# A change to a kernel

A Trainium2 kernel in raw Bass. Each change is traced through the code before it is run; then its result is given, and at the end why.

## The inputs

From the reference program:

~~~python
kernel_name = 'mk_hybrid_d1_jaxref_r4_7a97df'
~~~

The reference program's inputs, by name, type and shape:

~~~text
L0_attn_a_x: float32 [8, 512, 256]
L0_attn_a_c_attn_w: float32 [768, 256]
L0_attn_a_c_attn_b: float32 [768]
L0_attn_a_q2l_w: float32 [32, 16]
L0_attn_a_q2l_b: float32 [32]
L0_attn_a_kv2l_w: float32 [32, 16]
L0_attn_a_kv2l_b: float32 [32]
L0_attn_a_l2o_w: float32 [16, 32]
L0_attn_a_l2o_b: float32 [16]
L0_attn_a_wqk_w: float32 [32, 32]
L0_attn_a_wqk_b: float32 [32]
L0_attn_a_cproj_w: float32 [256, 256]
L0_attn_a_cproj_b: float32 [256]
L0_attn_b_gamma: float32 [256]
L0_attn_b_beta: float32 [256]
L0_attn_b_in_w: float32 [256, 1024]
L0_attn_b_conv_w: float32 [512, 4]
L0_attn_b_conv_b: float32 [512]
L0_attn_b_xproj_w: float32 [512, 96]
L0_attn_b_dt_w: float32 [64, 512]
L0_attn_b_dt_b: float32 [512]
L0_attn_b_A_log: float32 [512, 16]
L0_attn_b_D_skip: float32 [512]
L0_attn_b_conv_w_b: float32 [512, 4]
L0_attn_b_conv_b_b: float32 [512]
L0_attn_b_xproj_w_b: float32 [512, 96]
L0_attn_b_dt_w_b: float32 [64, 512]
L0_attn_b_dt_b_b: float32 [512]
L0_attn_b_A_log_b: float32 [512, 16]
L0_attn_b_D_skip_b: float32 [512]
L0_attn_b_merge_w: float32 [1024, 512]
L0_attn_b_out_w: float32 [512, 256]
L0_ffn_w_gate: float32 [704, 256]
L0_ffn_w_up: float32 [704, 256]
L0_ffn_w_down: float32 [256, 704]
~~~

## The kernel

This version passes the check below. Parts that the changes do not touch are left out, as marked.

~~~python
from contextlib import ExitStack
import numpy as np
import concourse.bass as bass
from concourse import mybir
from concourse.alu_op_type import AluOpType as ALU
ACT = mybir.ActivationFunctionType
AX = mybir.AxisListType
F32 = mybir.dt.float32
BF16 = mybir.dt.bfloat16
I32 = mybir.dt.int32
P = 128
B, T, C = 8, 512, 256
TT = T // P
CK = C // P
H, HD, L = 16, 16, 32
# ... lines 16 to 18 left out
FT = (F + P - 1) // P
FR = F - (FT - 1) * P
FH = F // 2
BLK = 16
DI, DS, DC, DR = 512, 16, 4, 64
DT = DI // P
PAD = DC - 1
# ... lines 26 to 58 stand in the diff
            return ctx.enter_context(nc.sbuf_tensor("sb_" + name, shape, dt))
        def sem(name):
            return ctx.enter_context(nc.semaphore(name))
# ... lines 62 to 68 stand in the diff
        w_lat = [[sb(f"w_lat{w}{r}", [P, CK, HL]) for r in range(2)] for w in range(2)]
        b_lat = sb("b_lat", [P, 2 * 2 * MT])
# ... lines 71 to 82 left out
        w_dt = sb("w_dt", [DR, 2, DI])
        b_dt = sb("b_dt", [P, 2, DT])
        neg_a = sb("neg_a", [P, 2, DT, DS])
        d_skip = sb("d_skip", [P, 2, DT])
# ... lines 87 to 89 left out
        xin = sb("xin", [P, TT, C])
        x = sb("x", [P, TT, C])
        xh = sb("xh", [P, TT, C])
        xT = sb("xT", [P, CK, T])
# ... lines 94 to 96 left out
        ve, rstd, minus_half = sb("ve", [P, TT]), sb("rstd", [P, TT]), sb("minus_half", [P, TT])
        minus_one = sb("minus_one", [P, 1])
# ... lines 99 to 105 stand in the diff
            if start is not None:
                place[0] = start
            n = int(np.prod(shape))
            a = place[0]
            place[0] += n
            assert place[0] <= ARENA, place[0]
            v = arena[0:rows, a:a + n]
            if len(shape) == 2:
                v = v.rearrange("p (a b) -> p a b", b=shape[1])
            if len(shape) == 3:
                v = v.rearrange("p (a b c) -> p a b c", b=shape[1], c=shape[2])
            return v
# ... lines 118 to 130 left out
        sg = area(2, F)
        hh = area(F)
        hq = area(2, F)
# ... lines 134 to 157 stand in the diff
        qk17, bq17 = area(2, 2 * L, rows=17), area(3 * H, rows=17)
        kv2l_a, l2oT, mt17 = area(17, rows=L), area(HD, rows=L), area(HD, rows=17)
        lob = area(HD, rows=1)
# ... lines 161 to 166 stand in the diff
        G = Steps(sem("gpsimd_steps"), known.get("G", {}))
        def col(ap, n):
# ... lines 169 to 175 stand in the diff
            (bq17[HD:HD + 1], d["c_ones"][:, 0:3 * H]),
            (kv2l_a[:, 0:HD], d["kv2l_w"]), (kv2l_a[:, HD:HD + 1], d["kv2l_b"].rearrange("(a b) -> a b", b=1)),
# ... lines 178 to 215 left out
            return rows_gu[:, i * F:i * F + F] if i < 2 * CK else rows_d[:, (i - 2 * CK) * F:(i - 2 * CK) * F + F]
        def spread(scales, i, n):
# ... lines 218 to 223 stand in the diff
            return 6 + t % 2 if t < TT - 1 else 4
# ... lines 225 to 228 left out
        def _(sp):
            sp.sem_inc(s_out, 1)
            sp.wait_ge(V.sem, V.at(0, "cleared"))
# ... lines 232 to 246 stand in the diff
            def chain(b=0):
                v.wait_ge(V.sem, V.now(b))
            def quantize(b, *jobs):
                def own():
                    v.wait_ge(V.sem, V.now(b) - (len(jobs) - 1))
# ... lines 252 to 255 left out
                for src, n, i, _ in jobs:
                    own()
                    v.tensor_scalar(q_s[:, i, 0:n // BLK], q_amax[:, i, 0:n // BLK], 1.0 / 6.0, 1e-12,
                                    ALU.mult, ALU.max).then_inc(V.sem, V.mark())
# ... lines 260 to 286 left out
            def measure(src, b, i, part):
                lo, hi = 2 * part, 2 * part + 2
                chain(b)
                for t in range(lo, hi):
                    v.bn_stats(stats[:, t], src[:, t]).then_inc(V.sem, V.mark())
                chain(b)
                v.tensor_tensor(halves[:, 0, lo:hi], stats[:, lo:hi, 1], stats[:, lo:hi, 4], ALU.add
                                ).then_inc(V.sem, V.mark())
                v.tensor_tensor(halves[:, 1, lo:hi], stats[:, lo:hi, 1], stats[:, lo:hi, 4], ALU.subtract
                                ).then_inc(V.sem, V.mark())
                v.tensor_tensor(halves[:, 2, lo:hi], stats[:, lo:hi, 2], stats[:, lo:hi, 5], ALU.add
                                ).then_inc(V.sem, V.mark())
                chain(b)
                v.tensor_scalar(mean[:, lo:hi], halves[:, 0, lo:hi], 0.5, None, ALU.mult).then_inc(V.sem, V.mark())
                v.scalar_tensor_tensor(halves[:, 3, lo:hi], halves[:, 1, lo:hi], 0.25, halves[:, 1, lo:hi],
                                       ALU.mult, ALU.mult).then_inc(V.sem, V.mark())
                v.tensor_scalar(halves[:, 4, lo:hi], halves[:, 2, lo:hi], 1.0 / C, EPS, ALU.mult, ALU.add
                                ).then_inc(V.sem, V.mark())
                chain(b)
                v.tensor_tensor(ve[:, lo:hi], halves[:, 3, lo:hi], halves[:, 4, lo:hi], ALU.add
                                ).then_inc(V.sem, V.mark("var", i, part))
            def normalize(src, dst, b, i, part):
                v.wait_ge(G.sem, G.at(b, "rstd", i, part))
                for t in range(2 * part, 2 * part + 2):
                    v.tensor_scalar(dst[:, t], src[:, t], mean[:, t:t + 1], rstd[:, t:t + 1],
                                    ALU.subtract, ALU.mult).then_inc(V.sem, V.mark("normed", i, t))
# ... lines 313 to 317 left out
            def ffn(b, f, meanwhile, after):
                def add(t):
                    v.wait_ge(E.sem, E.at(b, "down", f, t))
                    v.tensor_tensor(x[:, t], x[:, t], psum[:, 6, 0:C], ALU.add
                                    ).then_inc(V.sem, V.mark("ffn_out", f, t))
                layernorm(x, ffn_rows[f], b, 1 if f == 0 else 4, 1)
                for t in range(TT):
# ... lines 325 to 333 left out
                    if t + 2 < TT:
                        v.wait_ge(G.sem, G.at(b, "xq", f, t))
# ... lines 336 to 345 left out
            v.memset(w_proj[:, :, :], 0.0).then_inc(V.sem, V.mark())
# ... lines 347 to 352 stand in the diff
            v.tensor_copy(mt17, psum[0:17, 0, 0:HD]).then_inc(V.sem, V.mark("mt17"))
            for i in range(3 * CK):
                if i >= 2:
                    v.wait_ge(G.sem, G.at(0, "wq", i - 2))
                quantize(0, (weight_rows(i), F, i % 2, ("wq", i)))
            v.wait_ge(s_xin, 16)
            for part in range(2):
# ... lines 360 to 367 stand in the diff
                    v.wait_ge(E.sem, E.start(b) if j < 2 else E.at(b, "lat_ps", j))
                    if j >= 2:
                        v.wait_ge(G.sem, G.at(b, "lat", j - 2))
                    v.scalar_tensor_tensor(cs[:, j % 2], psum[:, bank], b_lat[:, (2 * w) * MT + m:(2 * w) * MT + m + 1],
                                           cos[:, :], ALU.add, ALU.mult).then_inc(V.sem, V.mark())
                    v.scalar_tensor_tensor(sn[:, j % 2], psum[:, bank + 1],
                                           b_lat[:, (2 * w + 1) * MT + m:(2 * w + 1) * MT + m + 1],
                                           sin[:, :], ALU.add, ALU.mult).then_inc(V.sem, V.mark("rope", j))
# ... lines 376 to 424 left out
                v.memset(xs[:, :, 0:PAD], 0.0).then_inc(V.sem, V.mark())
                v.memset(xs[:, :, PAD + T:TP], 0.0).then_inc(V.sem, V.mark("padded"))
                chain(b)
                for s in range(2):
                    turns = [(k, 2 * pair + i) for pair in range(DT // 2) for k in range(1, DC) for i in range(2)]
                    for k, m in turns:
# ... lines 431 to 433 left out
                        else:
                            v.wait_ge(V.sem, V.now(b) - 1)
# ... lines 436 to 539 stand in the diff
                    v.tensor_tensor(half[:, j], half[:, j], psum[:, 4 + j % 2], ALU.add).then_inc(V.sem, V.mark("whole", j))
                    chain(b)
                    v.tensor_tensor(yg[:, j], zs[:, j], half[:, j], ALU.mult).then_inc(V.sem, V.mark("yg", j))
                def mixed_in(t):
                    v.wait_ge(G.sem, G.at(b, "residual"))
# ... lines 545 to 554 left out
        def _(g):
            def power(b, i, part):
                w = slice(2 * part, 2 * part + 2)
                g.wait_ge(V.sem, V.at(b, "var", i, part))
                nc.gpsimd.tensor_tensor(rstd[:, w], ve[:, w], minus_half[:, w], ALU.pow
                                        ).then_inc(G.sem, G.mark("rstd", i, part))
            def scale(b, dst, n, i, *name):
                g.wait_ge(V.sem, V.at(b, "grid", *name))
                nc.gpsimd.tensor_tensor(by_block(dst), by_block(qn[i]), spread(q_s, i, n), ALU.mult
                                        ).then_inc(G.sem, G.mark(*name))
            def ffn(b, f):
# ... lines 566 to 570 left out
                for t in range(TT):
# ... lines 572 to 574 left out
                    if t + 2 < TT:
                        scale(b, xq[:, t + 2], C, 2 + t % 2, "xq", f, t + 2)
            for i in range(3 * CK):
# ... lines 578 to 585 stand in the diff
                    g.wait_ge(V.sem, V.at(b, "rope", j))
                    nc.gpsimd.tensor_tensor(lat[w][:, m], cs[:, j % 2], sn[:, j % 2], ALU.add
                                            ).then_inc(G.sem, G.mark("lat", j))
                    nc.gpsimd.memset(qf[:, j * qh:j * qh + qh], 0.0).then_inc(G.sem, G.mark("qf_zero", j))
                nc.gpsimd.memset(beside, 0.0).then_inc(G.sem, G.mark("val_zero"))
                ffn(b, 0)
                for part in range(2):
                    power(b, 2, part)
# ... lines 594 to 617 stand in the diff
            def copy(dst, src, *name):
                nc.scalar.activation(dst, src, ACT.Copy).then_inc(A.sem, A.mark(*name))
# ... lines 620 to 623 left out
            def ffn(b, f):
# ... lines 625 to 629 left out
                for t in range(TT + 1):
# ... lines 631 to 636 left out
                    if t >= 1:
# ... lines 638 to 641 left out
                        copy(hqT[:, q % 2, 0:4], psum[:, 4].rearrange("p (a b) -> p a b", b=P))
                        copy(hqT[:, q % 2, 4], psum[:, 5, 0:P])
# ... lines 644 to 656 stand in the diff
                for r in range(2):
                    for k in range(CK):
                        copy(w_lat[w][r][:, k], psum[:, (1 + 4 * w + 2 * r + k) % 8], "w_lat")
# ... lines 660 to 665 left out
            for k in range(CK):
                for c in range(3):
                    n = min(T, 2 * F - c * T)
                    copy(w_gu[:, k, c * T:c * T + n], psum[:, 3 * k + c, 0:n], "w_gu", k, c)
            a.wait_ge(E.sem, E.at(0, "w_down"))
            for c in range(FT):
# ... lines 672 to 679 stand in the diff
                    for r in range(4):
                        o = L * r
                        nc.scalar.activation(qf[o:o + L, 4 * m + r], psum[o:o + L, m % 2], ACT.Identity,
                                             bias=b_qk[o:o + L, 0:1], scale=SCALE).then_inc(A.sem, A.mark("qf", m))
                for t in range(TT):
                    a.wait_ge(E.sem, E.at(b, "val_ps", t))
                    if t == 0:
                        a.wait_ge(G.sem, G.at(b, "val_zero"))
# ... lines 688 to 695 left out
                for i in range(TT * H // 2):
# ... lines 697 to 701 left out
                    for e in range(2):
                        c = t * H + 2 * g2 + e
                        nc.scalar.activation(pr[:, i % 2, e, 0:kl], psum[:, 2 * (i % 2) + e, 0:kl], ACT.Exp,
                                             bias=nmax[:, c:c + 1], accum_out=esum[:, c:c + 1]
# ... lines 706 to 710 left out
                for k in range(CK):
                    a.wait_ge(E.sem, E.at(b, "hT_ps", k))
                    nc.scalar.activation(xT[:, k], psum[:, k], ACT.Identity, bias=beta[:, k:k + 1],
                                         scale=gamma[:, k:k + 1]).then_inc(A.sem, A.mark("hT", k))
                a.wait_ge(V.sem, V.at(b, "padded"))
                def first_tap(s, m):
                    o = 0 if s == 0 else 2 * PAD
                    nc.scalar.activation(xc[s][:, m], xs[:, m, o:o + T], ACT.Identity, bias=b_conv[:, s, m:m + 1],
                                         scale=w_conv[:, s, m, 0:1]).then_inc(A.sem, A.mark("tap", s, m))
# ... lines 720 to 729 left out
                def silu_conv(s):
                    for m in range(DT):
                        a.wait_ge(V.sem, V.at(b, "conv", s, m))
                        nc.scalar.activation(xc[s][:, m], xc[s][:, m], ACT.Silu).then_inc(A.sem, A.mark("xc", s, m))
# ... lines 734 to 739 left out
                silu_z(2)
# ... lines 741 to 798 stand in the diff
            def accumulate(dst, pairs, *name):
                for i, (lhs, rhs) in enumerate(pairs):
                    mm = pe.matmul(dst, lhs, rhs, start=(i == 0), stop=(i == len(pairs) - 1))
                if name:
                    mm.then_inc(E.sem, E.mark(*name))
            def turn(dst, src, *name):
                mm = pe.transpose(dst, src, ident[0:src.shape[0], 0:src.shape[0]])
                if name:
                    mm.then_inc(E.sem, E.mark(*name))
            def turn_rows(b, which, k):
                if k >= 1:
                    pe.wait_ge(A.sem, A.at(b, "xT", which, k - 1))
# ... lines 811 to 821 left out
            def ffn(b, f, turn_first):
# ... lines 823 to 842 left out
                gate_up(0)
# ... lines 844 to 850 stand in the diff
                            latents(b, j, ("next_lat_ps", j), xT_ready=("xT", "next", CK - 1))
                    pe.wait_ge(G.sem, G.at(b, "hq", f, t))
                    if t >= 1:
                        pe.wait_ge(A.sem, A.at(b, "hqT_sb", f, t - 1))
                    for c in range(FT):
                        M = P if c < FT - 1 else FR
                        turn(psum[0:M, 4 + c // 4, (c % 4) * P:(c % 4) * P + P], hq[:, t % 2, c * P:c * P + M],
# ... lines 858 to 864 stand in the diff
                        pe.wait_ge(V.sem, V.at(b, "ffn_out", f, t - 1))
                    rows = [P] * (FT - 1) + [FR]
                    accumulate(psum[:, 6, 0:C],
# ... lines 868 to 901 left out
            pe.wait_ge(G.sem, G.at(0, "wq", 3 * CK - 1))
# ... lines 903 to 910 left out
            accumulate(psum[0:17, 7, 0:1], [(e16[:, :], ones[:, 0:1])], "set_up")
            pe.wait_ge(V.sem, V.at(0, "normed", "first", TT - 1))
            for k in range(CK):
# ... lines 914 to 921 stand in the diff
                        if 2 <= j < 2 * MT:
# ... lines 923 to 925 left out
                    if m >= 1:
                        q = m - 1
                        pe.wait_ge(G.sem, G.at(b, "lat", 2 * q))
# ... lines 929 to 937 left out
                def score(i):
# ... lines 939 to 945 left out
                    for e in range(2):
# ... lines 947 to 950 left out
                        mm = pe.matmul(dst[:, t * P:kl], identb[:, :], maskb[:, :], start=False, stop=True)
                    mm.then_inc(E.sem, E.mark("score", i))
                def mix(t, g4):
# ... lines 954 to 957 left out
                    for k in range(t + 1):
                        for r in range(4):
                            h = 4 * g4 + r
                            mm = pe.matmul(psum[L * r:L * r + L, 6 + t % 2, g4 * P:g4 * P + P],
# ... lines 962 to 1008 left out
                for m in range(DT):
                    accumulate(psum[:, 2 + m], [(w_in[:, k, m * P:m * P + P], xT[:, k]) for k in range(CK)], "xs_ps", m)
# ... lines 1011 to 1060 stand in the diff
                    accumulate(psum[:, 4 + j % 2],
                               [(w_merge[:, k, j * P:j * P + P], ycat[:, k]) for k in range(DT, 2 * DT)], "merged", j)
                pe.wait_ge(V.sem, V.at(b, "yg", DT - 1))
# ... lines 1064 to 1070 left out
        return {"V": V.table(), "A": A.table(), "E": E.table(), "G": G.table()}
def constants():
    bf16 = mybir.dt.np(BF16)
# ... lines 1074 to 1089 stand in the diff
def kernel(**inputs):
    import concourse.bacc as bacc
# ... lines 1092 to 1098 left out
    known = {}
    for _ in range(2):
# ... lines 1101 to 1104 left out
        known = hybrid_block(nc, known, d, out)
    result = run_bass_kernel_spmd(nc, [{"in_" + n: a for n, a in data.items()}], core_ids=[0])
    return result.results[0]["out_x"]
~~~

## The check

Each version is built for the chip and then run in the instruction-level simulator with its race detector on. The run must end, and the outputs must be finite and agree with the reference within bounds. A version can fail by a data race, a semaphore race, a deadlock, NaN or inf, wrong values, a read of memory that it has not written, or a refusal by the build. The simulator fills memory that was never written with NaN and refuses most reads of bytes that still belong to an earlier tile.

## Change 1, to the kernel above

~~~diff
--- before.py
+++ after.py
@@ -26,33 +26,36 @@
 TP = T + 2 * PAD
 XD = DR + 2 * DS
 EPS = 1e-5
-LATE_START, LATE_END = (2, 8), (6, 12)
-NORM_AT = (2, 6)
+NP, NQ = 2 * DT, DS // 2
+SLOTS = 4
+NORM_AT = ((5, 2), (6, 2))
 SCALE = float(L) ** -0.5
 NEG = -1e30
 MAGIC = 1.5 * 2.0 ** 22
 EXPONENT = 0x7F800000
+LEAST, MOST = -1e-22, 1e25
 TIE = 1.0 + 2.0 ** -22
 class Steps:
     def __init__(self, sem, known):
         self.sem, self.known = sem, known
-        self.n = self.before = 0
+        self.n = self.b = 0
         self.names = {}
     def mark(self, *name):
         self.n += 1
         if name:
-            self.names[name] = self.n
+            self.names[(self.b,) + name] = self.n
         return 1
-    def loop(self):
-        self.before = self.n
+    def batch(self, b):
+        self.b = b
+        self.names[(b, "start")] = self.n
     def at(self, b, *name):
-        return b * self.known.get("per", 1) + self.known.get(name, 1)
+        return self.known.get((b,) + name, 1)
     def start(self, b):
-        return b * self.known.get("per", 1) + self.known.get("before", 1)
+        return self.known.get((b, "start"), 1)
     def now(self, b=0):
-        return b * self.known.get("per", 1) + self.n
+        return self.n
     def table(self):
-        return {**self.names, "per": self.n - self.before, "before": self.before}
+        return self.names
 def hybrid_block(nc, known, d, out):
     with ExitStack() as ctx:
         def sb(name, shape, dt=F32):
@@ -62,7 +65,6 @@
         ident = sb("ident", [P, P])
         identb = sb("identb", [P, P], BF16)
         maskb = sb("maskb", [P, P], BF16)
-        sel = sb("sel", [96, 2 * DS, P], BF16)
         cos, sin = sb("cos", [P, T]), sb("sin", [P, T])
         ones = sb("ones", [1, P])
         e16 = sb("e16", [1, 17])
@@ -99,7 +101,7 @@
         nmax, esum, einv = sb("nmax", [P, TT * H]), sb("esum", [P, TT * H]), sb("einv", [P, TT * H])
         NB = F // BLK
         q_amax, q_s, q_r = sb("q_amax", [P, 4, NB]), sb("q_s", [P, 4, NB]), sb("q_r", [P, 4, NB])
-        ARENA = 24800
+        ARENA = 25700
         arena = sb("arena", [P, ARENA])
         place = [0]
         def area(*shape, start=None, rows=P):
@@ -134,24 +136,16 @@
         hqT = area(2, FT, P)
         ffn_rows, ffn_xT = [xh, area(TT, C)], [xT, area(CK, T)]
         xs = area(DT, TP, start=0)
-        dt = [area(DT, T), xs.rearrange("p a b -> p (a b)")[:, 0:DT * T].rearrange("p (a b) -> p a b", b=T)]
-        u = area(DT, T)
+        half = arena[:, 0:DT * T].rearrange("p (a b) -> p a b", b=T)
+        u, dt = area(2, T), area(2, T)
+        soft = area(4, T)
+        yg = soft
         ycat = area(2 * DT, T)
         zs = area(DT, T)
-        dA = area(2, DT, T)
-        dBu = area(3, DT, T)
-        bs = area(2, T)
-        xds = [dBu[0:XD, 2, 2], dBu[0:XD, 2, 3]]
-        spls = [area(T // 2, rows=96).bitcast(BF16), area(T // 2, rows=96).bitcast(BF16)]
-        parts, part2 = dBu[0:96, 2, 0, 0:T // 2].bitcast(BF16), dBu[0:96, 2, 0, T // 2:T].bitcast(BF16)
-        rest = dBu[0:96, 2, 1]
-        sp_e, sp_l, sp_w = dA[:, 0], dA[:, 1], dBu[:, 0]
-        late_e = xT
-        late_w = xh.rearrange("p a c -> p (a c)").rearrange("p (a t) -> p a t", t=T)
-        late_l = xin.rearrange("p a c -> p (a c)").rearrange("p (a t) -> p a t", t=T)
+        bc = [area(2, 2, T) for _ in range(SLOTS)]
+        dBu = [area(2, T) for _ in range(SLOTS)]
+        xds = [area(T, rows=XD), area(T, rows=XD)]
         xc = [ycat[:, 0:DT], ycat[:, DT:2 * DT]]
-        yg = u
-        half = dt[0]
         wat = area(3 * H, C, start=4200, rows=HD)
         rows_gu = area(2 * F * CK)
         rows_d = area(CK * F)
@@ -161,6 +155,8 @@
         a_log = area(2, DT * DS)
         psum = ctx.enter_context(nc.psum_tensor("banks", [P, 8, T], F32))
         s_w, s_xin, s_out = sem("weights_loaded"), sem("x_loaded"), sem("out_stored")
+        s_rows = [sem("b_c_rows_stored_0"), sem("b_c_rows_stored_1")]
+        s_bc = [sem(f"b_c_spread_{i}") for i in range(SLOTS)]
         V = Steps(sem("vector_steps"), known.get("V", {}))
         A = Steps(sem("scalar_steps"), known.get("A", {}))
         E = Steps(sem("tensor_steps"), known.get("E", {}))
@@ -169,7 +165,7 @@
             return ap.rearrange("(a p) -> p a", p=n)
         loads = [
             (ident[:, :], d["c_ident"]), (identb[:, :], d["c_identb"]), (maskb[:, :], d["c_mask"]),
-            (sel[:, :, :], d["c_sel"]), (cos[:, :], d["c_cos"]), (sin[:, :], d["c_sin"]),
+            (cos[:, :], d["c_cos"]), (sin[:, :], d["c_sin"]),
             (ones[:, :], d["c_ones"]), (e16[:, :], d["c_e16"]),
             (wat, d["c_attn_w"].rearrange("(s j) c -> j s c", j=HD)),
             (bq17[0:HD], d["c_attn_b"].rearrange("(s j) -> j s", j=HD)),
@@ -218,6 +214,7 @@
             return scales[:, i, 0:n // BLK].unsqueeze(2).to_broadcast([P, n // BLK, BLK])
         x_dram = d["x"].rearrange("b (t p) c -> b p t c", p=P)
         out_dram = out.rearrange("b (t p) c -> b p t c", p=P)
+        rows_bc = nc.dram_tensor("rows_bc", (B, 2, 2 * DS, T), F32, kind="Internal").ap()
         def lat_bank(j):
             return 2 - 2 * j if j < 2 else 2 + 2 * ((j - 1) % 3)
         def einv_bank(t):
@@ -232,15 +229,26 @@
             for dst, src in loads:
                 sp.dma_start(dst, src, allow_slow_non_contiguous=True).then_inc(s_w, 16)
             sp.dma_start(xin[:, :, :], x_dram[0]).then_inc(s_xin, 16)
-            with sp.Fori(0, B - 1) as b:
-                sp.wait_ge(V.sem, V.at(b, "dt", 1, 1))
-                sp.dma_start(xin[:, :, :], x_dram[b + 1]).then_inc(s_xin, 16)
+            def spread_rows(b, load_next):
+                for s in range(2):
+                    sp.wait_ge(A.sem, A.at(b, "xd", s))
+                    sp.dma_start(rows_bc[b, s], xds[s][DR:XD]).then_inc(s_rows[s], 16)
+                for k in range(NP * NQ):
+                    p, q = divmod(k, NQ)
+                    s = p // DT
+                    if p % DT == 0 and q == 0:
+                        sp.wait_ge(s_rows[s], b * 16 + 16)
+                    if k >= SLOTS:
+                        sp.wait_ge(V.sem, V.at(b, "hc", k - SLOTS))
+                    rows = rows_bc[b, s].rearrange("(c n) t -> c n t", n=DS)[:, 2 * q:2 * q + 2]
+                    sp.dma_start(bc[k % SLOTS], rows.unsqueeze(0).to_broadcast([P, 2, 2, T])
+                                 ).then_inc(s_bc[k % SLOTS], 16)
+                    if k == SLOTS and load_next:
+                        sp.dma_start(xin[:, :, :], x_dram[b + 1]).then_inc(s_xin, 16)
+            for b in range(B):
+                spread_rows(b, b + 1 < B)
                 sp.wait_ge(V.sem, V.at(b, "ffn_out", 1, TT - 1))
                 sp.dma_start(out_dram[b], x[:, :, :]).then_inc(s_out, 16)
-            sp.wait_ge(V.sem, V.at(B - 1, "dt", 1, 1))
-            sp.dma_start(xin[:, :, :], x_dram[B - 1]).then_inc(s_xin, 16)
-            sp.wait_ge(V.sem, V.at(B - 1, "ffn_out", 1, TT - 1))
-            sp.dma_start(out_dram[B - 1], x[:, :, :]).then_inc(s_out, 16)
             sp.wait_ge(s_out, 16 * B + 1)
         @block.vector
         def _(v):
@@ -347,6 +355,9 @@
             v.memset(minus_one[:, :], -1.0).then_inc(V.sem, V.mark())
             v.memset(minus_half[:, :], -0.5).then_inc(V.sem, V.mark("cleared"))
             v.wait_ge(s_w, LOADED)
+            v.wait_ge(A.sem, A.at(0, "rates"))
+            v.tensor_scalar(neg_a[:, :, :, :], neg_a[:, :, :, :], -1.0, LEAST, ALU.mult, ALU.min
+                            ).then_inc(V.sem, V.mark("neg_a"))
             v.tensor_scalar(qk17[:, :, L:2 * L:2], qk17[:, :, 1:L:2], -1.0, None, ALU.mult).then_inc(V.sem, V.mark())
             v.tensor_copy(qk17[:, :, L + 1:2 * L:2], qk17[:, :, 0:L:2]).then_inc(V.sem, V.mark("qk17"))
             v.wait_ge(E.sem, E.at(0, "mt17"))
@@ -360,8 +371,8 @@
                 layernorm(xin, xh, 0, "first", part)
             v.wait_ge(A.sem, A.at(0, "set_up"))
             v.wait_ge(E.sem, E.at(0, "set_up"))
-            V.loop()
-            with v.Fori(0, B) as b:
+            for b in range(B):
+                V.batch(b)
                 for j in range(2 * MT):
                     m, w = j // 2, j % 2
                     bank = lat_bank(j)
@@ -436,104 +447,35 @@
                         v.scalar_tensor_tensor(xc[s][:, m], xs[:, m, o:o + T], w_conv[:, s, m, k:k + 1],
                                                xc[s][:, m], ALU.mult, ALU.add
                                                ).then_inc(V.sem, V.mark("conv", s, m) if k == DC - 1 else V.mark())
-                def pre_dt(s):
-                    for m in range(DT):
-                        v.wait_ge(E.sem, E.at(b, "dt_ps", s, m))
-                        v.tensor_scalar(dt[s][:, m], psum[:, 4 * (1 - s) + m], b_dt[:, s, m:m + 1], None, ALU.add
-                                        ).then_inc(V.sem, V.mark("a", s, m))
-                def split(s):
-                    lo, hi = DR, XD
-                    xd, spl = xds[s], spls[s]
-                    v.wait_ge(A.sem, A.at(b, "xd", s))
-                    v.tensor_copy(parts[lo:hi], xd[lo:hi]).then_inc(V.sem, V.mark())
+                def make_ycat(p):
+                    s, m = divmod(p, DT)
+                    v.wait_ge(E.sem, E.at(b, "summed", p * NQ + NQ - 1))
+                    v.scalar_tensor_tensor(ycat[:, p], ycat[:, p], d_skip[:, s, m:m + 1], psum[:, 4 + p % 2],
+                                           ALU.mult, ALU.add).then_inc(V.sem, V.mark("ycat", p))
+                for k in range(NP * NQ):
+                    p, q = divmod(k, NQ)
+                    s = p // DT
+                    v.wait_ge(A.sem, A.at(b, "dA", k))
+                    v.wait_ge(G.sem, G.at(b, "dBu", k))
+                    states = psum[:, 2 * (k % 2):2 * (k % 2) + 2]
+                    a2 = states.rearrange("p e t -> p (e t)")
+                    b2 = dBu[k % SLOTS].rearrange("p e t -> p (e t)")
+                    if s == 1:
+                        a2, b2 = a2[:, ::-1], b2[:, ::-1]
+                    v.tensor_tensor_scan(a2, a2, b2, 0.0, ALU.mult, ALU.add).then_inc(V.sem, V.mark("scan", k))
                     chain(b)
-                    v.tensor_tensor(rest[lo:hi], xd[lo:hi], parts[lo:hi], ALU.subtract).then_inc(V.sem, V.mark())
-                    v.tensor_copy(spl[0:2 * DS], parts[lo:hi]).then_inc(V.sem, V.mark())
-                    chain(b)
-                    v.tensor_copy(part2[lo:hi], rest[lo:hi]).then_inc(V.sem, V.mark())
-                    chain(b)
-                    v.tensor_tensor(rest[lo:hi], rest[lo:hi], part2[lo:hi], ALU.subtract).then_inc(V.sem, V.mark())
-                    v.tensor_copy(spl[2 * DS:4 * DS], part2[lo:hi]).then_inc(V.sem, V.mark())
-                    chain(b)
-                    v.tensor_copy(spl[4 * DS:6 * DS], rest[lo:hi]).then_inc(V.sem, V.mark("split", s))
-                    chain(b)
-                pre_dt(0)
-                split(0)
-                for m in range(DT):
-                    v.wait_ge(A.sem, A.at(b, "e", m))
-                    v.tensor_scalar(sp_w[:, m], sp_e[:, m], 1.0, 1.0, ALU.add, ALU.subtract).then_inc(V.sem, V.mark())
-                    if m >= 1:
-                        v.wait_ge(V.sem, V.now(b) - 1)
-                        v.tensor_tensor(sp_w[:, m - 1], sp_e[:, m - 1], sp_w[:, m - 1], ALU.subtract
-                                        ).then_inc(V.sem, V.mark())
-                chain(b)
-                v.tensor_tensor(sp_w[:, DT - 1], sp_e[:, DT - 1], sp_w[:, DT - 1], ALU.subtract
-                                ).then_inc(V.sem, V.mark())
-                for m in range(DT + 1):
-                    if m < DT:
-                        v.wait_ge(A.sem, A.at(b, "ln", m))
-                        v.scalar_tensor_tensor(sp_l[:, m], dt[0][:, m], 0.0, sp_l[:, m], ALU.max, ALU.add
-                                               ).then_inc(V.sem, V.mark())
-                    if m >= 1:
-                        v.wait_ge(V.sem, V.now(b) - (1 if m < DT else 0))
-                        v.tensor_tensor(dt[0][:, m - 1], sp_l[:, m - 1], sp_w[:, m - 1], ALU.add
-                                        ).then_inc(V.sem, V.mark("dt", 0, m - 1))
-                chain(b)
-                def late_softplus(q):
-                    half = dt[1][:, 2 * q:2 * q + 2]
-                    v.wait_ge(A.sem, A.at(b, "late_l", q))
-                    v.scalar_tensor_tensor(late_l, half, 0.0, late_l, ALU.max, ALU.add).then_inc(V.sem, V.mark())
-                    chain(b)
-                    v.wait_ge(G.sem, G.at(b, "late_diff", q))
-                    v.tensor_tensor(half, late_l, late_e[:, :, :], ALU.add).then_inc(V.sem, V.mark("dt", 1, q))
-                    chain(b)
-                def clear_edge(s, i):
-                    edge = 0 if s == 0 else T - 1
-                    v.memset(dA[:, i, :, edge:edge + 1], 0.0).then_inc(V.sem, V.mark("edge", s, i))
-                def make_u(s):
-                    v.tensor_tensor(u, dt[s], xc[s], ALU.mult).then_inc(V.sem, V.mark("u", s))
-                def make_ycat(s):
-                    v.wait_ge(E.sem, E.at(b, "summed", s, DS - 1))
-                    for m in range(DT):
-                        v.scalar_tensor_tensor(ycat[:, s * DT + m], xc[s][:, m], d_skip[:, s, m:m + 1], psum[:, m],
-                                               ALU.mult, ALU.add).then_inc(V.sem, V.mark("ycat", s, m))
-                clear_edge(0, 0)
-                clear_edge(0, 1)
-                make_u(0)
-                pre_dt(1)
-                split(1)
-                for s in range(2):
-                    for n in range(DS):
-                        j = s * DS + n
-                        v.wait_ge(G.sem, G.at(b, "dBu", s, n))
-                        if j == DS - 1:
-                            clear_edge(1, 0)
-                            make_u(1)
-                        v.wait_ge(A.sem, A.at(b, "dA", s, n))
-                        a2 = dA[:, n % 2].rearrange("p a t -> p (a t)")
-                        b2 = dBu[:, j % 3].rearrange("p a t -> p (a t)")
-                        if s == 1:
-                            a2, b2 = a2[:, ::-1], b2[:, ::-1]
-                        v.tensor_tensor_scan(b2, a2, b2, 0.0, ALU.mult, ALU.add
-                                             ).then_inc(V.sem, V.mark("scan", s, n))
-                        chain(b)
-                        if j == DS - 1:
-                            clear_edge(1, 1)
-                        v.wait_ge(E.sem, E.at(b, "wide_c", s, n))
-                        v.tensor_tensor(dBu[:, j % 3], dBu[:, j % 3],
-                                        psum[:, 5 + n % 2].unsqueeze(1).to_broadcast([P, DT, T]),
-                                        ALU.mult).then_inc(V.sem, V.mark("hc", s, n))
-                        if s == 0 and n in LATE_END:
-                            late_softplus(LATE_END.index(n))
-                        if j == DS:
-                            make_ycat(0)
-                        if s == 1 and n in NORM_AT:
-                            if n == NORM_AT[0]:
-                                v.wait_ge(s_xin, b * 16 + 32)
-                            measure(xin, b, 0, NORM_AT.index(n))
-                        if s == 1 and n - 2 in NORM_AT:
-                            normalize(xin, xh, b, 0, NORM_AT.index(n - 2))
-                make_ycat(1)
+                    v.tensor_tensor(dBu[k % SLOTS], states, bc[k % SLOTS][:, 1], ALU.mult
+                                    ).then_inc(V.sem, V.mark("hc", k))
+                    if q == 1 and p >= 1:
+                        make_ycat(p - 1)
+                    if (p, q) in NORM_AT and b + 1 < B:
+                        part = NORM_AT.index((p, q))
+                        if part == 0:
+                            v.wait_ge(s_xin, b * 16 + 32)
+                        measure(xin, b, 0, part)
+                    if (p, q - 2) in NORM_AT and b + 1 < B:
+                        normalize(xin, xh, b, 0, NORM_AT.index((p, q - 2)))
+                make_ycat(NP - 1)
                 for j in range(DT):
                     v.wait_ge(E.sem, E.at(b, "merged", j))
                     v.wait_ge(A.sem, A.at(b, "half_merged", j))
@@ -578,8 +520,8 @@
                 scale(0, weight_rows(i), F, i % 2, "wq", i)
             power(0, "first", 0)
             power(0, "first", 1)
-            G.loop()
-            with g.Fori(0, B) as b:
+            for b in range(B):
+                G.batch(b)
                 qh, beside = H // (2 * MT), val.rearrange("p t (h o) -> p t h o", o=2 * HD)[:, :, :, HD:2 * HD]
                 for j in range(2 * MT):
                     m, w = j // 2, j % 2
@@ -594,24 +536,51 @@
                     power(b, 3, part)
                 g.wait_ge(V.sem, V.at(b, "normed", 2, TT - 1))
                 nc.gpsimd.tensor_tensor(x[:, :, :], x[:, :, :], xh[:, :, :], ALU.add).then_inc(G.sem, G.mark("residual"))
-                for s in range(2):
-                    g.wait_ge(V.sem, V.at(b, "u", s))
-                    for n in range(DS):
-                        g.wait_ge(A.sem, A.at(b, "bs", s, n))
-                        j = s * DS + n
-                        if j >= 3:
-                            g.wait_ge(E.sem, E.at(b, "summed", *divmod(j - 3, DS)))
-                        if j == 2:
-                            g.wait_ge(V.sem, V.at(b, "split", 1))
-                        nc.gpsimd.tensor_tensor(dBu[:, j % 3], u, bs[:, n % 2].unsqueeze(1).to_broadcast([P, DT, T]),
-                                                ALU.mult).then_inc(G.sem, G.mark("dBu", s, n))
-                        if s == 1 and n - 1 in NORM_AT:
-                            power(b, 0, NORM_AT.index(n - 1))
-                        if s == 0 and n in LATE_END:
-                            q = LATE_END.index(n)
-                            g.wait_ge(A.sem, A.at(b, "late_w", q))
-                            nc.gpsimd.tensor_tensor(late_e[:, :, :], late_e[:, :, :], late_w, ALU.subtract
-                                                    ).then_inc(G.sem, G.mark("late_diff", q))
+                def soft_sum(p):
+                    g.wait_ge(A.sem, A.at(b, "soft_ln", p))
+                    nc.gpsimd.tensor_tensor(soft[:, 1], soft[:, 1], soft[:, 3], ALU.add
+                                            ).then_inc(G.sem, G.mark("soft_sum", p))
+                def soft_rest(p):
+                    g.wait_ge(A.sem, A.at(b, "soft_back", p))
+                    nc.gpsimd.tensor_tensor(soft[:, 0], soft[:, 0], soft[:, 2], ALU.subtract
+                                            ).then_inc(G.sem, G.mark("soft_rest", p))
+                def make_dt(p):
+                    if p >= 2:
+                        g.wait_ge(A.sem, A.at(b, "dA", (p - 2) * NQ + NQ - 1))
+                    g.wait_ge(G.sem, G.now(b))
+                    nc.gpsimd.tensor_tensor(dt[:, p % 2], soft[:, 0], soft[:, 1], ALU.add
+                                            ).then_inc(G.sem, G.mark("dt", p))
+                def make_u(p):
+                    edge = 0 if p < DT else T - 1
+                    g.wait_ge(G.sem, G.at(b, "dt", p))
+                    nc.gpsimd.tensor_tensor(u[:, p % 2], dt[:, p % 2], ycat[:, p], ALU.mult
+                                            ).then_inc(G.sem, G.mark("u", p))
+                    g.wait_ge(G.sem, G.now(b))
+                    nc.gpsimd.memset(dt[:, p % 2, edge:edge + 1], MOST).then_inc(G.sem, G.mark("edge", p))
+                soft_sum(0)
+                soft_rest(0)
+                make_dt(0)
+                make_u(0)
+                for k in range(NP * NQ):
+                    p, q = divmod(k, NQ)
+                    g.wait_ge(s_bc[k % SLOTS], b * (16 * NP * NQ // SLOTS) + 16 * (k // SLOTS + 1))
+                    if k >= SLOTS:
+                        g.wait_ge(E.sem, E.at(b, "summed", k - SLOTS))
+                    if q == 0:
+                        g.wait_ge(G.sem, G.at(b, "u", p))
+                    nc.gpsimd.tensor_tensor(dBu[k % SLOTS], u[:, p % 2].unsqueeze(1).to_broadcast([P, 2, T]),
+                                            bc[k % SLOTS][:, 0], ALU.mult).then_inc(G.sem, G.mark("dBu", k))
+                    if p + 1 < NP:
+                        if q == 2:
+                            soft_sum(p + 1)
+                        if q == 3:
+                            soft_rest(p + 1)
+                        if q == 4:
+                            make_dt(p + 1)
+                        if q == 5:
+                            make_u(p + 1)
+                    if (p, q - 1) in NORM_AT and b + 1 < B:
+                        power(b, 0, NORM_AT.index((p, q - 1)))
                 ffn(b, 1)
         @block.scalar
         def _(a):
@@ -644,13 +613,11 @@
                         copy(hqT[0:FR, q % 2, 5], psum[0:FR, 5, P:2 * P], "hqT_sb", f, q)
                         if q + 2 < TT:
                             turned_x(q + 2)
-                        if f == 1 and q == TT - 2:
+                        if f == 1 and q == TT - 2 and b + 1 < B:
                             take_rows(b, "next")
             a.wait_ge(s_w, LOADED)
             nc.scalar.activation(neg_a[:, :, :, :].rearrange("p s a n -> p (s a n)"),
-                                 a_log.rearrange("p s n -> p (s n)"), ACT.Exp).then_inc(A.sem, A.mark())
-            a.wait_ge(A.sem, A.now())
-            nc.scalar.activation(neg_a[:, :, :, :], neg_a[:, :, :, :], ACT.Copy, scale=-1.0).then_inc(A.sem, A.mark())
+                                 a_log.rearrange("p s n -> p (s n)"), ACT.Exp).then_inc(A.sem, A.mark("rates"))
             nc.scalar.activation(b_qk[:, :], b_qk[:, :], ACT.Copy, scale=SCALE).then_inc(A.sem, A.mark())
             a.wait_ge(E.sem, E.at(0, "w_lat"))
             for w in range(2):
@@ -672,8 +639,8 @@
                 M = P if c < FT - 1 else FR
                 copy(w_down[0:M, c], psum[0:M, c // 2, (c % 2) * C:(c % 2) * C + C], "set_up")
             take_rows(0, "first")
-            A.loop()
-            with a.Fori(0, B) as b:
+            for b in range(B):
+                A.batch(b)
                 for m in range(MT):
                     a.wait_ge(G.sem, G.at(b, "qf_zero", 2 * m + 1))
                     a.wait_ge(E.sem, E.at(b, "qf_ps", m))
@@ -741,58 +708,64 @@
                 silu_z(3)
                 take_xd(0)
                 silu_conv(1)
-                for m in range(DT):
-                    a.wait_ge(V.sem, V.at(b, "a", 0, m))
-                    nc.scalar.activation(sp_e[:, m], dt[0][:, m], ACT.Abs).then_inc(A.sem, A.mark())
-                    a.wait_ge(A.sem, A.now(b))
-                    nc.scalar.activation(sp_e[:, m], sp_e[:, m], ACT.Exp, scale=-1.0).then_inc(A.sem, A.mark("e", m))
                 take_xd(1)
-                a.wait_ge(A.sem, A.now(b) - 1)
-                for m in range(DT):
-                    nc.scalar.activation(sp_l[:, m], sp_e[:, m], ACT.Ln, bias=1.0).then_inc(A.sem, A.mark("ln", m))
-                def late_softplus(q, step):
-                    half = dt[1][:, 2 * q:2 * q + 2]
-                    a.wait_ge(A.sem, A.now(b))
-                    if step == 0:
-                        if q == 0:
-                            a.wait_ge(V.sem, V.at(b, "a", 1, DT - 1))
-                        else:
-                            a.wait_ge(V.sem, V.at(b, "dt", 1, q - 1))
-                        nc.scalar.activation(late_e[:, :, :], half, ACT.Abs).then_inc(A.sem, A.mark())
-                        a.wait_ge(A.sem, A.now(b))
-                        nc.scalar.activation(late_e[:, :, :], late_e[:, :, :], ACT.Exp, scale=-1.0
-                                             ).then_inc(A.sem, A.mark())
-                    if step == 1:
-                        nc.scalar.activation(late_w, late_e[:, :, :], ACT.Identity, bias=1.0).then_inc(A.sem, A.mark())
-                    if step == 2:
-                        nc.scalar.activation(late_l, late_w, ACT.Ln).then_inc(A.sem, A.mark("late_l", q))
-                    if step == 3:
-                        nc.scalar.activation(late_w, late_w, ACT.Identity, bias=minus_one[:, :]
-                                             ).then_inc(A.sem, A.mark("late_w", q))
+                nc.scalar.preload_act_table_set("natural_log_exp_and_others")
+                def soft_in(p):
+                    s, m = divmod(p, DT)
+                    a.wait_ge(E.sem, E.at(b, "dt_ps", p))
+                    if p >= 1:
+                        a.wait_ge(G.sem, G.at(b, "dt", p - 1))
+                    nc.scalar.activation(soft[:, 0], psum[:, 6], ACT.Abs, bias=b_dt[:, s, m:m + 1]
+                                         ).then_inc(A.sem, A.mark("soft_abs", p))
+                    nc.scalar.activation(soft[:, 1], psum[:, 6], ACT.Relu, bias=b_dt[:, s, m:m + 1]
+                                         ).then_inc(A.sem, A.mark("soft_relu", p))
+                def soft_exp(p):
+                    a.wait_ge(A.sem, A.at(b, "soft_abs", p))
+                    nc.scalar.activation(soft[:, 0], soft[:, 0], ACT.Exp, scale=-1.0
+                                         ).then_inc(A.sem, A.mark("soft_exp", p))
+                def soft_one(p):
+                    a.wait_ge(A.sem, A.at(b, "soft_exp", p))
+                    nc.scalar.activation(soft[:, 2], soft[:, 0], ACT.Identity, bias=1.0
+                                         ).then_inc(A.sem, A.mark("soft_one", p))
+                def soft_ln(p):
+                    a.wait_ge(A.sem, A.at(b, "soft_one", p))
+                    nc.scalar.activation(soft[:, 3], soft[:, 2], ACT.Ln).then_inc(A.sem, A.mark("soft_ln", p))
+                def soft_back(p):
+                    a.wait_ge(A.sem, A.at(b, "soft_ln", p))
+                    nc.scalar.activation(soft[:, 2], soft[:, 2], ACT.Identity, bias=minus_one[:, :]
+                                         ).then_inc(A.sem, A.mark("soft_back", p))
                 def take_half(i):
                     a.wait_ge(E.sem, E.at(b, "half_merge", i))
                     copy(half[:, i], psum[:, 7], "half_merged", i)
-                a.wait_ge(V.sem, V.at(b, "edge", 0, 0))
-                for s in range(2):
-                    for n in range(DS):
-                        a.wait_ge(E.sem, E.at(b, "wide_b", s, n))
-                        if s * DS + n >= 2:
-                            a.wait_ge(G.sem, G.at(b, "dBu", *divmod(s * DS + n - 2, DS)))
-                        copy(bs[:, n % 2], psum[:, 4], "bs", s, n)
-                        if n < 2:
-                            a.wait_ge(V.sem, V.at(b, "edge", s, n))
-                        if n >= 2:
-                            a.wait_ge(V.sem, V.at(b, "scan", s, n - 2))
-                        o = 1 if s == 0 else 0
-                        for m in range(DT):
-                            nc.scalar.activation(dA[:, n % 2, m, o:o + T - 1], dt[s][:, m, o:o + T - 1], ACT.Exp,
-                                                 scale=neg_a[:, s, m, n:n + 1]).then_inc(A.sem, A.mark("dA", s, n))
-                        for q, first in enumerate(LATE_START):
-                            if s == 0 and first <= n < first + 4:
-                                late_softplus(q, n - first)
-                        if s == 1 and n >= DT and n % DT == 0:
-                            take_half(n // DT - 1)
-                take_half(DT - 1)
+                soft_in(0)
+                soft_exp(0)
+                soft_one(0)
+                soft_ln(0)
+                soft_back(0)
+                for k in range(NP * NQ):
+                    p, q = divmod(k, NQ)
+                    s, m = divmod(p, DT)
+                    if q == 0:
+                        a.wait_ge(G.sem, G.at(b, "edge", p))
+                    if k >= 2:
+                        a.wait_ge(V.sem, V.at(b, "hc", k - 2))
+                    for e in range(2):
+                        n = 2 * q + e
+                        nc.scalar.activation(psum[:, 2 * (k % 2) + e], dt[:, p % 2], ACT.Exp,
+                                             scale=neg_a[:, s, m, n:n + 1]).then_inc(A.sem, A.mark("dA", k))
+                    if p + 1 < NP:
+                        if q == 0:
+                            soft_in(p + 1)
+                        if q == 1:
+                            soft_exp(p + 1)
+                            soft_one(p + 1)
+                        if q == 2:
+                            soft_ln(p + 1)
+                        if q == 3:
+                            soft_back(p + 1)
+                    i = k - DT * NQ - 4
+                    if i > 0 and i % 4 == 3 and i // 4 < DT:
+                        take_half(i // 4)
                 ffn(b, 1)
         @block.tensor
         def _(pe):
@@ -844,7 +817,7 @@
                 for t in range(TT):
                     if t + 1 < TT:
                         gate_up(t + 1)
-                    elif f == 1:
+                    elif f == 1 and b + 1 < B:
                         turn_rows(b, "next", 1)
                         pe.wait_ge(V.sem, V.at(b, "h", f, t))
                         for j in range(2):
@@ -858,7 +831,7 @@
                              *(("hqT", f, t) if c == FT - 1 else ()))
                     if t + 2 < TT:
                         turn_x(t + 2)
-                    if f == 1 and t == TT - 2:
+                    if f == 1 and t == TT - 2 and b + 1 < B:
                         turn_rows(b, "next", 0)
                     pe.wait_ge(A.sem, A.at(b, "hqT_sb", f, t))
                     if t >= 1:
@@ -914,8 +887,8 @@
                 turn_rows(0, "first", k)
             for j in range(2):
                 latents(0, j, ("first_lat_ps", j), xT_ready=("xT", "first", CK - 1))
-            E.loop()
-            with pe.Fori(0, B) as b:
+            for b in range(B):
+                E.batch(b)
                 pe.wait_ge(V.sem, V.start(b))
                 for m in range(MT + 1):
                     for j in (2 * m, 2 * m + 1):
@@ -1011,50 +984,39 @@
                 for j in range(DT):
                     accumulate(psum[:, (6 + j) % 8],
                                [(w_in[:, k, DI + j * P:DI + j * P + P], xT[:, k]) for k in range(CK)], "z_ps", j)
+                def make_dt(p):
+                    s, m = divmod(p, DT)
+                    pe.wait_ge(A.sem, A.at(b, "xd", s))
+                    if p >= 1:
+                        pe.wait_ge(A.sem, A.at(b, "soft_relu", p - 1))
+                    accumulate(psum[:, 6], [(w_dt[:, s, m * P:m * P + P], xds[s][0:DR])], "dt_ps", p)
                 for s in range(2):
                     pe.wait_ge(A.sem, A.at(b, "xc", s, DT - 1))
                     accumulate(psum[0:XD, 2 + s], [(w_x[:, s, k], xc[s][:, k]) for k in range(DT)], "xd_ps", s)
-                    pe.wait_ge(A.sem, A.at(b, "xd", s))
-                    for m in range(DT):
-                        accumulate(psum[:, 4 * (1 - s) + m], [(w_dt[:, s, m * P:m * P + P], xds[s][0:DR])],
-                                   "dt_ps", s, m)
-                pe.wait_ge(V.sem, V.at(b, "split", 0))
-                def widen_b(j):
-                    s, n = divmod(j, DS)
-                    if j >= 1:
-                        pe.wait_ge(A.sem, A.at(b, "bs", *divmod(j - 1, DS)))
-                    pe.matmul(psum[:, 4], sel[:, n], spls[s], start=True, stop=True
-                              ).then_inc(E.sem, E.mark("wide_b", s, n))
-                widen_b(0)
-                for j in range(2 * DS + 1):
-                    if j + 1 < 2 * DS:
-                        widen_b(j + 1)
-                    if j < 2 * DS:
-                        s, n = divmod(j, DS)
-                        if j >= 2:
-                            pe.wait_ge(V.sem, V.at(b, "hc", *divmod(j - 2, DS)))
-                        pe.matmul(psum[:, 5 + j % 2], sel[:, DS + n], spls[s], start=True, stop=True
-                                  ).then_inc(E.sem, E.mark("wide_c", s, n))
-                    if j > DS:
-                        i, k = divmod(j - DS - 1, DT)
-                        if j == DS + 1:
-                            pe.wait_ge(V.sem, V.at(b, "ycat", 0, DT - 1))
+                    if s == 0:
+                        make_dt(0)
+                for j in range(NP * NQ):
+                    p, q = divmod(j, NQ)
+                    if q == 0 and p + 1 < NP:
+                        make_dt(p + 1)
+                    if q == 0 and p >= 2:
+                        pe.wait_ge(V.sem, V.at(b, "ycat", p - 2))
+                    pe.wait_ge(V.sem, V.at(b, "hc", j))
+                    for e in range(2):
+                        mm = pe.matmul(psum[:, 4 + p % 2], ident[:, :], dBu[j % SLOTS][:, e],
+                                       start=(q == 0 and e == 0), stop=(q == NQ - 1 and e == 1))
+                    mm.then_inc(E.sem, E.mark("summed", j))
+                    i, k = divmod(j - DT * NQ - 4, DT)
+                    if 0 <= i < DT:
+                        if i == 0 and k == 0:
+                            pe.wait_ge(V.sem, V.at(b, "ycat", DT - 1))
                         if i >= 1 and k == 0:
                             pe.wait_ge(A.sem, A.at(b, "half_merged", i - 1))
                         mm = pe.matmul(psum[:, 7], w_merge[:, k, i * P:i * P + P], ycat[:, k],
                                        start=(k == 0), stop=(k == DT - 1))
                         if k == DT - 1:
                             mm.then_inc(E.sem, E.mark("half_merge", i))
-                    if j >= 1:
-                        s, n = divmod(j - 1, DS)
-                        pe.wait_ge(V.sem, V.at(b, "hc", s, n))
-                        if j - 1 == DS:
-                            pe.wait_ge(V.sem, V.at(b, "ycat", 0, DT - 1))
-                        for m in range(DT):
-                            mm = pe.matmul(psum[:, m], ident[:, :], dBu[:, (j - 1) % 3, m],
-                                           start=(n == 0), stop=(n == DS - 1))
-                        mm.then_inc(E.sem, E.mark("summed", s, n))
-                pe.wait_ge(V.sem, V.at(b, "ycat", 1, DT - 1))
+                pe.wait_ge(V.sem, V.at(b, "ycat", NP - 1))
                 for j in range(DT):
                     if j >= 2:
                         pe.wait_ge(V.sem, V.at(b, "whole", j - 2))
@@ -1074,16 +1036,12 @@
     rates = 1.0 / 10000.0 ** (np.arange(0, L, 2, dtype=np.float32) / np.float32(L))
     angle = np.outer(np.arange(T, dtype=np.float32), rates.astype(np.float32)).astype(np.float32)
     tile4 = lambda a: np.ascontiguousarray(np.tile(np.repeat(a, 2, axis=-1).T, (P // L, 1)).astype(np.float32))
-    sel = np.zeros((3, 2 * DS, 2 * DS, P), np.float32)
-    for r in range(2 * DS):
-        sel[:, r, r, :] = 1.0
     e16 = np.zeros((1, 17), np.float32)
     e16[0, 16] = 1.0
     return {
         "c_ident": np.eye(P, dtype=np.float32),
         "c_identb": np.eye(P, dtype=np.float32).astype(bf16),
         "c_mask": (np.triu(np.ones((P, P), np.float32), 1) * np.float32(NEG)).astype(bf16),
-        "c_sel": sel.reshape(96, 2 * DS, P).astype(bf16),
         "c_cos": tile4(np.cos(angle)), "c_sin": tile4(np.sin(angle)),
         "c_ones": np.ones((1, P), np.float32), "c_e16": e16,
     }
~~~

### Trace

1. The hunks in order.
- Constants: `NP` = 8, `NQ` = 8, `SLOTS` = 4, new `NORM_AT`; `Steps` keys its names by batch.
- `sel` goes; the arena grows to 25700, with new `u`, `dt`, `soft`, `bc`, `dBu`, `xds`, `half`.
- Semaphores `s_rows` and `s_bc`; DRAM tensor `rows_bc`; SP gets `spread_rows`, with an `xin` load at k = 4.
- V: `neg_a` clamp, scan in PSUM banks 0-3, `make_ycat`. G: soft steps, `dt`, `u`, `dBu`. A: softplus and `dA`.
- A and PE skip "next" work in the last batch. PE: `make_dt` in bank 6, sums in banks 4/5, half merge in bank 7. `c_sel` goes.

2. Steps. A missing name makes `at` return 1, so could a wait pass early? `mark` stores `(self.b,) + name`, and each engine calls `batch(b)` at its loop head. Set-up names are stored under b = 0 and read with 0. Latents made in batch b for b+1 are awaited through `E.start(b + 1)`, the count at that batch's head. The new waits on `hc`, `summed`, `dA`, `soft_*`, `dt`, `u`, `edge`, `dt_ps` and `ycat` each have a mark in the same batch.

3. Arena, in fp32 elements: xs ends at 2072, u 3096, dt 4120, soft 6168, ycat 10264, zs 12312, bc 20504, dBu 24600, xds 25624. That is below 25700. Growth is 3600 bytes per partition, while `sel` frees 32*128*2 = 8192. `yg` = soft lies at 4120-6168, where the old `u` lay; ycat and zs keep their places. Overlap with the later FFN areas is therefore unchanged for these.

4. `half` now covers 0-2048, the place of xs. Can A write it while xs is read? The first `take_half` is at k = 39, and A passed every "conv" wait in `silu_conv(1)`. Closed.

5. SP rows. `rows_bc[b, s]` is [32, 512], stored from partitions 64-95 of `xds[s]` after "xd". The spread waits `s_rows[s] >= b*16+16` at k = 0 and k = 32. The Trainium skill's DMA page says queue order does not order a DMA that reads what an earlier DMA wrote, and the full count does; this wait supplies it. The view `[:, 2q:2q+2]` is [2, 2, 512], matching each `bc` slot with B at index 0 and C at 1.

6. Slot reuse. DMA k = 4 waits "hc" 0; V waited "dBu" 0 before it, so both readers of slot 0 are done. G waits 256*b + 16*(k//4+1): 16 at k = 0, 32 at k = 4, 256 at k = 63, and 16 transfers per slot and batch give 256. One DMA per semaphore is in flight, since its predecessor was awaited before hc. For k < 4 of the next batch, SP has waited "ffn_out" and "xd", the latter after all earlier arena use. No mixed count arises.

7. `dBu[k % 4]`: G waits `summed` k-4, PE's last read. V scans it after "dBu", `chain` follows, then hc overwrites it, then PE reads after "hc". Ordered.

8. PSUM banks 0-3. A writes banks 0,1 for even k and 2,3 for odd, after hc k-2. At k = 0 and 1 the former contents are z (banks 0,1) and xd (2,3), both evacuated by A earlier. V reads one PSUM input per instruction, as the PSUM page of the Trainium skill demands: scan takes `a2` from PSUM and `b2` from SBUF; hc likewise. All are fp32, which PSUM writes allow. The pair of banks is contiguous, 1024 elements.

9. Segment reset. For the joined scan, does e = 1 inherit e = 0's state? `edge` sets dt at column 0 (or T-1 reversed) to 1e25, after u has read dt. neg_a is at most -1e-22, so the exponent is at most -1000 and exp gives 0. At neg_a = -16 it is -1.6e26, still finite. A waits "edge" p at q = 0. The reset holds in both directions.

10. Softplus slots. `soft_in(p)` waits "dt" p-1, after which G has read all four. `soft_sum` waits "soft_ln", later than relu; `soft_rest` waits "soft_back"; `make_dt` waits `G.now`. `make_dt(p)` also waits dA of p-2's last step. u's slot p-2 was last read before k = (p-1,5), and G's wait there on summed (p-1,1) proves it complete. `make_u` reads ycat as silu output, made by A before the soft chain; V replaces column p only at (p+1,1), or after the loop for p = 7.

11. Banks 4-7. Bank 4+p%2 restarts at q = 0 after "ycat" p-2, its reader; each group owns its bank, so `start` disturbs no other. Bank 6: `make_dt(p)` waits "soft_relu" p-1, after Abs and Relu have both read. Bank 7: PE forms half i over j = 36+4i to 39+4i and waits "half_merged" i-1; A copies at k = 39, 43, 47, 51. The final `merged` comes after ycat 7.

12. Is there a cycle? At k = 39 A issues dA 39, then waits half_merge 0, which needs hc 39: satisfiable. At k = 43 G needs soft_back(6), which A issues before its `take_half(1)`. V at 44 waits rstd from G at 43, which needs var from V at 42. At (p,0) A waits dt_ps p+1, which PE issues before waiting for hc (p,0). The prologue's softplus needs no `bc`. No cycle.

13. `xin`: load b+1 waits hc 0 of b; the printed reads after it start with measure at (5,2), after `b*16+32`. The last batch drops load, wait, measure, power and normalize alike; A and PE use the same `b + 1 < B` for "next". xh is rewritten after the residual, ordered through G's dBu.

14. Set-up: V clamps neg_a after "rates", and A reads it only after G's edge. `preload_act_table_set` is a name the printed code does not define; its acceptance is not shown, and the functions after it up to `ffn(b, 1)` (Abs, Relu, Exp, Identity, Ln, Copy) fit that set. `take_xd` and the readers of `LOADED` are left out.

15. The riskiest new access is the spread DMA into `bc[k % SLOTS]`; `sp.wait_ge(V.sem, V.at(b, "hc", k - SLOTS))` closes its reuse and `s_bc` its arrival. Nothing traced fails, so a pass is expected; what doubt remains is in the builder and the omitted lines.

Verdict before the run: it passes the check (chance of passing: 83 in 100).

### Result

The version passed the check.

## Why change 1 passed

A near version produced NaN or inf:

~~~text
NonfiniteError: dt.float32@sb_arena_set+3096:[[25700, 128], [1, 512]]_scaled_and_biased has 128 nonfinite elements, 0.1953125%
~~~

From that version to this one:

~~~diff
--- before.py
+++ after.py
@@ -34,5 +34,5 @@
 MAGIC = 1.5 * 2.0 ** 22
 EXPONENT = 0x7F800000
-LEAST, MOST = -1e-30, 3e38
+LEAST, MOST = -1e-22, 1e25
 TIE = 1.0 + 2.0 ** -22
 class Steps:
~~~

The fragile place is the reset between the two segments of the joined `tensor_tensor_scan`. It needs `dA` to be 0 at the first column, in scan order, of the segment scanned second. The code gets that by writing `MOST` into one edge column of `dt` and letting `ACT.Exp` run with `scale=neg_a`.

The rule has two sides, both arithmetic on the code. `MOST` times the smallest rate must underflow `exp`; `MOST` times the largest rate must stay within fp32, about 3.4e38.

`LEAST, MOST = -1e-22, 1e25` meets both. The clamp `-1.0, LEAST, ALU.mult, ALU.min` keeps every rate at or below -1e-22, so the product is at most -1000 and `exp` gives 0. Overflow would need a rate beyond about 3.4e13 in magnitude.

The near version's `MOST` of 3e38 overflows for any rate beyond about 1.13 in magnitude. Its message names `dt` at offset 3096, the start of `dt` (2072 + 1024), after scale and bias. The 128 nonfinite elements of 128 × 512 are 0.1953125%, one per partition, which matches the edge column.

The ScalarE page of the Trainium skill gives exp of −Inf as 0, measured, so the near version's reset would likely still work on a chip (not run); the checker refuses the intermediate.

The trace in hindsight. The forecast was right. Step 9 decided it: it bounded the exponent at -1000 on one side and tested a large rate on the other, finding -1.6e26 finite. Those are the two conditions the near version separates. Step 14 errs in one detail, named below. The rate of -16 in step 9 was an assumed input value; the margin, about 3.4e13, makes the assumption harmless. Step 14 left open whether `preload_act_table_set` is accepted, and the pass settles that for the build. Its claim that all the listed functions fit the set holds: the same ScalarE page lists exp and ln for that set and says that relu, copy, identity and abs appear in every set. Step 14 rightly noted `take_xd` as left out, but it was only partly right about the readers of `LOADED`: `v.wait_ge(s_w, LOADED)` and `a.wait_ge(s_w, LOADED)` are printed, and it is PE's reader and the definition of `LOADED` that are not. Step 15 ranked the `bc` DMA as riskiest, whereas the near version broke at the constant of step 9.

To carry over. When a large sentinel is multiplied by data to force `exp` to 0, check the product at both ends: the smallest multiplier must still underflow `exp`, and the largest must keep the scaled intermediate finite in fp32.
